# A change to a kernel

A Trainium2 kernel in raw Bass. Each change is traced through the code before it is run; then its result is given, and at the end why.

## The inputs

From the reference program:

~~~python
kernel_name = 'mk_gnn_resnorm_d2_gnn_r8_a479c0'
~~~

The reference program's inputs, by name, type and shape:

~~~text
x: float32 [1024, 768]
src: int32 [16384]
dst: int32 [16384]
L0_gnn_W1: float32 [768, 6144]
L0_gnn_a_src1: float32 [8, 768]
L0_gnn_a_dst1: float32 [8, 768]
L0_gnn_b1: float32 [6144]
L0_gnn_W2: float32 [6144, 768]
L0_gnn_a_src2: float32 [1, 768]
L0_gnn_a_dst2: float32 [1, 768]
L0_gnn_b2: float32 [768]
L1_gnn_W1: float32 [768, 768]
L1_gnn_b1: float32 [768]
L1_gnn_W2: float32 [768, 768]
L1_gnn_b2: float32 [768]
~~~

## The kernel

This version passes the check below. Parts that the changes do not touch are left out, as marked.

~~~python
import concourse.bass as bass
from concourse import mybir
from contextlib import ExitStack
F32 = mybir.dt.float32
F32R = mybir.dt.float32r
BF16 = mybir.dt.bfloat16
F16 = mybir.dt.float16
I16 = mybir.dt.int16
I32 = mybir.dt.int32
ALU = mybir.AluOpType
ACT = mybir.ActivationFunctionType
AX = mybir.AxisListType
P = 128
N = 1024
NB = N // P
# ... lines 16 to 18 left out
H = 8
E = 16384
ET = E // P
HALF = N // 2
# ... lines 23 to 32 left out
def split_products(nc, out, stationary, moving, first, last, grouped=True):
    (sh, sl), (mh, ml) = stationary, moving
    nc.tensor.matmul(out, sh, mh, start=first, stop=False, skip_group_check=not grouped)
    nc.tensor.matmul(out, sh, ml, start=False, stop=False, skip_group_check=not grouped)
    return nc.tensor.matmul(out, sl, mh, start=False, stop=last, skip_group_check=not grouped)
def gnn_resnorm(nc, x, src, dst, gat_w1, gat_a_src1, gat_a_dst1, gat_b1, gat_w2, gat_a_src2, gat_a_dst2, gat_b2,
                gcn_w1, gcn_b1, gcn_w2, gcn_b2, out):
    ctx = ExitStack()
    def sem(name):
        return nc.alloc_semaphore(name=name)
    with ctx:
        place = [SBUF_FROM]
        def sb(name, shape, dt, at=place):
            size = 2 if dt in (BF16, F16, I16) else 4
# ... lines 47 to 52 left out
        countT = sb("countT", [P, NB, N], I16)
# ... lines 54 to 66 left out
        banks = [psum[:, 512 * i:512 * (i + 1)] for i in range(8)]
# ... lines 68 to 75 left out
        def put(name, offset, shape, dt):
            size = 2 if dt in (BF16, F16, I16) else 4
            for n in shape[1:]:
                size *= n
            assert FREE + offset + size <= SBUF_TO, name
            return nc.alloc_sbuf_tensor_at(name, shape, dt, offset=FREE + offset)
        sxh = put("sxh", 0, [P, NB, D], F32R)
        sxl = put("sxl", 24576, [P, NB, D], F32R)
        cl = put("cl", 49152, [P, NB, HALF], F32R)
        ch = put("ch", 73792, [P, NB, HALF], F32R)
        x1 = put("x1", 139328, [P, NB, D], F32)
# ... lines 87 to 97 stand in the diff
    countT, ident, ones, ones_r = t["countT"], t["ident"], t["ones"], t["ones_r"]
    src_logit, src_logit02, dst_logit, bias1 = t["src_logit"], t["src_logit02"], t["dst_logit"], t["bias1"]
    dinv, gcn_bias1, many_i, a2_cols = t["dinv"], t["gcn_bias1"], t["many_i"], t["a2_cols"]
    logits_d, expo_d, dinv_d, mask_d, h2_d, h_d = (t[n] for n in ("logits_d", "expo_d", "dinv_d", "mask_d", "h2_d", "h_d"))
    x, gat_w1, gat_w2 = t["x"], t["gat_w1"], t["gat_w2"]
    logits2_d, x1_d = t["logits2_d"], t["x1_d"]
    x1, sxh, sxl, ch = t["x1"], t["sxh"], t["sxl"], t["ch"]
    xTh = put("xTh", 0, [P, FB, N], F32R)
# ... lines 106 to 114 left out
    a_bc = [put(f"a_bc{i}", 157696 + 4096 * i, [P, 2, CW], F32) for i in range(2)]
    staged = [put(f"staged{i}", 165888 + 2048 * i, [P, NB, P], BF16) for i in range(2)]
    lane_sums = put("lane_sums", 169984, [P, N], F32)
    ident_b = put("ident_b", 179200, [P, P], BF16)
    mask_late = put("mask_late", 174080, [P, 2, N], BF16)
    hot_key = [put("hot_key0", 86016, [P, SLOTS, NB * WD], BF16), put("hot_key1", 165888, [P, SLOTS, NB * WD], BF16)]
    hot_low = [put("hot_low0", 96256, [P, P, SLOTS], BF16), put("hot_low1", 176128, [P, P, SLOTS], BF16)]
    xr = put("xr", 102400, [P, NB, D], F32)
# ... lines 123 to 129 stand in the diff
    lane_i = put("lane_i", early + 9216, [P, NB * WD], I32)
    pair_i = put("pair_i", early + 11264, [NW, P], I32)
    win_i = put("win_i", early + 11776, [P, NW], I32)
    touchT = put("touchT", early + 12288, [NW, 2, P], F32)
    late = 184320
    key_f = put("key_f", late, [P, 2, P], F32)
    keyT = put("keyT", 182784, [P, 2 * P], F32)
# ... lines 137 to 144 stand in the diff
    range_i = put("range_i", late + 5376, [NW, 2], I32)
    small = 190464
    logit_parts = put("logit_parts", small, [P, NB, H, 2, 2], F32)
    logitT = put("logitT", small + 1024, [2 * NB, P], F32)
    dinvT = put("dinvT", small + 1536, [NB, P], F32)
    top = put("top", small + 2048, [P, HNB], F32)
    expo = put("expo", small + 2080, [P, 2, HNB], F32)
    deg = put("deg", small + 2176, [P, NB], F32)
# ... lines 153 to 196 left out
    moments = put("moments1", 100032, [P, NB, 2], F32)
    root = put("root1", 100096, [P, NB], F32)
    shift = put("shift1", 100128, [P, NB], F32)
    mask2 = put("mask2", 120832, [P, NB, N], BF16)
    a2_turned = [put("a2_turned0", 24576, [P, D], F32), put("a2_turned1", 12288, [P, D], F32)]
    turned = put("turned", 28672, [P, 2, HALF], F32)
    edges_in, rows_ready, const_g, const_v, const_c = (sem(n) for n in ("edges_in", "rows_ready", "const_g", "const_v", "const_c"))
    x_in = [sem(f"x_in{i}") for i in range(2)]
# ... lines 205 to 212 stand in the diff
    staged_done, staged_turned, deg_sum, mask_done = sem("staged_done"), sem("staged_turned"), sem("deg_sum"), sem("mask_done")
    mask_out = [sem(f"mask_out{i}") for i in range(2)]
    deg_step, root_done, dinv_done = sem("deg_step"), sem("root_done"), sem("dinv_done")
    dinvT_full, dinvT_done, dinv_out, many_full, many_done = (sem(n) for n in ("dinvT_full", "dinvT_done", "dinv_out", "many_full", "many_done"))
    w_in = [sem(f"w_in{i}") for i in range(2)]
    a_in = [sem(f"a_in{i}") for i in range(2)]
    w_hi, w0_lo, w_lo = sem("w_hi"), sem("w0_lo"), sem("w_lo")
    main_full, main_hi, main_lo, part_sum = sem("main_full"), sem("main_hi"), sem("main_lo"), sem("part_sum")
# ... lines 221 to 241 left out
    conv_sync, conv_gpsimd, conv_scalar, conv_vector, conv_tensor = graph_convolution(
        nc, put, banks, t, list(hot_ready + hot_free), agg_full, x1_normed, x1_out, sx_hi, sx_lo, bank_free, c_hi, c_loops)
# ... lines 244 to 250 left out
    def rest(c):
        return banks[3 * (c // 2) + 1][:, (c % 2) * REST:(c % 2 + 1) * REST]
    def row_parts(c):
        return ((0, 0, D),) if c % 2 == 0 else ((0, REST, CW), (CW, 0, REST))
    LOGITS2 = [(b, 0) for b in range(HNB)] + [(b, 1) for b in range(HNB)] + [(HNB, 0), (HNB + 1, 0), (HNB, 1), (HNB + 1, 1)] + \
              [(NB - 2, 0), (NB - 1, 0), (NB - 2, 1), (NB - 1, 1)]
    def logits2_by(b, k):
        return LOGITS2.index((b, k)) + 1
# ... lines 259 to 267 stand in the diff
    TURN_AT = {(4, 4): 0, (9, 2): 1, (10, 4): 2}
    TURNED_AT = {(4, 5): 0, (9, 3): 1, (10, 6): 2}
    SAVE_AT = {(4, 7): 0, (9, 5): 1, (11, 0): 2}
    SUMS_AT = [(5, 2), (5, 6), (6, 2), (6, 6)]
    DEG_PARTS = len(SUMS_AT)
    EXPONENTS_AT = [(7, 1), (8, 1), (10, 5)]
    def segments(q):
# ... lines 275 to 282 left out
            parts_before.append(parts_before[-1] + 2 * len(segments(q)))
    def mask_of(b):
        return mask[:, b, :] if b < HNB else mask_late[:, b % 2, :]
    def saved_steps(engine, g):
        q = ((g + 1) * P - 1) // CW
        for i in range(4):
            engine.wait_ge(h_saved[i], 16 * (2 * q + 2))
# ... lines 290 to 296 stand in the diff
            def load_weights(q):
                sp.dma_start(wr[q % 2][:, :, :], gat_w1[:, q * CW:(q + 1) * CW].rearrange("(f p) c -> p f c", p=P)).then_inc(w_in[q % 2], 16)
            def load_vectors(q):
                for k, name in enumerate(("gat_a_src1", "gat_a_dst1")):
                    sp.dma_start(a_bc[q % 2][:, k, :], t[name].rearrange("h c -> (h c)")[q * CW:(q + 1) * CW].partition_broadcast(P)).then_inc(a_in[q % 2], 16)
            def save_mask(b):
                sp.wait_ge(mask_done, 2 * b + 2)
# ... lines 304 to 330 left out
            sp.dma_start(edge_i[:, 0, :], t["src"].rearrange("(t p) -> t p", p=P)).then_inc(edges_in, 16)
            sp.dma_start(edge_i[:, 1, :], t["dst"].rearrange("(t p) -> t p", p=P)).then_inc(edges_in, 16)
# ... lines 333 to 339 left out
            for q in range(QN):
                for b in range(NB):
# ... lines 342 to 369 left out
                    if (q, b) == (5, 1):
                        sp.wait_ge(count_out, NW)
# ... lines 372 to 456 left out
            conv_sync(sp)
        @block.gpsimd
        def _(pool):
            nc.gpsimd.iota(lane_i[:, :], pattern=[[1, NB * WD]], base=0, channel_multiplier=0).then_inc(const_g, 1)
            nc.gpsimd.iota(pair_i[:, :], pattern=[[1, EP], [0, 2]], base=0, channel_multiplier=0).then_inc(const_g, 1)
            nc.gpsimd.iota(win_i[:, :], pattern=[[WD, NW]], base=0, channel_multiplier=0).then_inc(const_g, 1)
            nc.gpsimd.memset(ident[:, :], 0.0).then_inc(const_g, 1)
# ... lines 464 to 471 stand in the diff
                        pool.sem_clear(done)
                for b in (2 * (q - QM), 2 * (q - QM) + 1):
                    if 0 <= b < NB:
                        if b >= 2:
                            pool.wait_ge(staged_turned, b - 1)
                        nc.gpsimd.tensor_copy(staged[b % 2][:, :, :], countT[:, :, b * P:(b + 1) * P]).then_inc(staged_done, 1)
                i = (q + 1) % 2
                for f in range(FB):
                    pool.wait_ge(w_hi, FB * (q + 1) + f + 1)
                    nc.gpsimd.tensor_tensor(wl[i][:, f, :], wr[i][:, f, :], wh[i][:, f, :].bitcast(F32), ALU.subtract).then_inc(w_lo, 1)
# ... lines 482 to 491 left out
        def _(act):
            def weights_high(q, f):
                act.wait_ge(w_in[q % 2], 16 * (q // 2 + 1))
                nc.scalar.copy(wh[q % 2][:, f, :], wr[q % 2][:, f, :]).then_inc(w_hi, 1)
            def x_high(g):
                act.wait_ge(x_turned, g + 1)
                nc.scalar.copy(xTh[:, g % FB, (g // FB) * HALF:(g // FB + 1) * HALF], x_bank(g)[:, :]).then_inc(x_hi, 1)
# ... lines 499 to 503 left out
            nc.scalar.copy(key16[:, 0:P], banks[5][:, 0:P]).then_inc(key_out, 1)
            act.wait_ge(cols_full, 1)
            nc.scalar.copy(ident_b[:, :], ident[:, :]).then_inc(cols_done, 1)
            nc.scalar.copy(bias1[:, :], banks[4][:, 0:H * FB]).then_inc(cols_done, 1)
            nc.scalar.copy(a2_cols[:, :, :], banks[4][:, 256:256 + 2 * FB].rearrange("p (k c) -> p c k", k=2)).then_inc(cols_done, 1)
            nc.scalar.copy(gcn_bias1[:, :], banks[4][:, 256 + 2 * FB:256 + 3 * FB]).then_inc(cols_done, 1)
            for g in range(FB):
                if g == 0:
                    act.wait_ge(key_made, 2)
                x_high(g)
            for f in range(FB):
# ... lines 515 to 521 stand in the diff
                    act.wait_ge(h_saved[n % 4], 16 * (n // 4))
                nc.scalar.copy(st[n % 4][:, :, 0, :], banks[n % 6][:, :].rearrange("p (g c) -> p g c", g=4)).then_inc(main_hi, 1)
            def exponentials(v, i):
                if i == 0:
                    act.wait_ge(expo_in, 16 * (v + 1))
                if v * NB + i >= 2:
                    act.wait_ge(p_full, v * NB + i - 1)
                h = v % H
                nc.scalar.activation(e1[:, i % 2, :], expo_bc[:, 0, :], ACT.Exp, bias=src_logit[:, h, i:i + 1])
                nc.scalar.activation(e2[:, i % 2, :], expo_bc[:, 1, :], ACT.Exp, bias=src_logit02[:, h, i:i + 1]).then_inc(e_done, 1)
            def weight_high(v, i):
# ... lines 533 to 537 left out
                nc.scalar.copy(ph[v % 2][:, i, :], pf[:, i % 2, :]).then_inc(p_hi, 1)
            for q in range(QN):
                for b in range(NB):
# ... lines 541 to 551 left out
                    if q * NB + b in COUNT_AFTER:
                        count_leaves(COUNT_AFTER[q * NB + b])
# ... lines 554 to 571 left out
                    if (q, b) == (10, 2):
                        act.wait_ge(dinvT_full, 1)
                        nc.scalar.copy(dinvT[:, :], banks[7][0:NB, 0:P]).then_inc(dinvT_done, 1)
            weight_high(0, NB - 1)
            def second_high(g):
# ... lines 577 to 581 left out
                nc.scalar.copy(w2h[:, g % 3, :], w2r[:, g % 3, :]).then_inc(w2_hi, 1)
# ... lines 583 to 594 left out
            def leave_direct(c):
                nc.scalar.copy(rows[c // 2][:, c % 2, 0:CW], direct(c)[:, :]).then_inc(rows_out, 1)
            def leave_turned():
                for j in range(2):
                    for i in range(2):
                        nc.scalar.copy(rows[i][:, :, CW + j * P:CW + (j + 1) * P],
                                       banks[1 + 3 * j][:, 2 * i * P:(2 * i + 2) * P].rearrange("p (c n) -> p c n", c=2)).then_inc(rows_out, 1)
            def leave_rest(i):
                act.wait_ge(rows_turned, 1)
                nc.scalar.copy(rows[i][:, :, CW:D], banks[1 + 3 * i][:, :].rearrange("p (c f) -> p c f", c=2)).then_inc(rows_out, 1)
            def sum_high(v):
# ... lines 606 to 610 left out
                nc.scalar.copy(psum_h[:, :], psum_rows[:, :]).then_inc(sum_hi, 1)
            def early_high(b):
                act.wait_ge(h2_in[b // 2], 16)
                nc.scalar.copy(gh[0][:, b, 0:D], h2r[:, b, :]).then_inc(g_hi, 1)
# ... lines 615 to 692 left out
            def late_high(c):
                for to, at, n in row_parts(c):
                    last = nc.scalar.copy(gh[1][:, c, to:to + n], block_rows(c)[:, at:at + n])
# ... lines 696 to 708 left out
            for j in range(2):
                nc.scalar.copy(turned[:, j, :], banks[1 + 3 * j][:, :]).then_inc(rows_out, 1)
# ... lines 711 to 719 left out
            for c in (2, 3):
                for to, at, n in row_parts(c):
                    last = nc.scalar.copy(h2_late[:, c - 2, to:to + n], block_rows(c)[:, at:at + n])
                last.then_inc(late_out, 1)
            act.wait_ge(top2_sum, NB + HNB)
            nc.scalar.copy(logit_row[1][:, :], banks[6][:, :]).then_inc(row_out, 1)
            act.wait_ge(expo2_step, 7)
            for half in range(2):
                for i in range(NB + 1):
                    if i < NB:
                        if half == 1 and i == 0:
                            for k in range(2):
                                act.wait_ge(expo2_full, 3 + k)
                                nc.scalar.copy(expo_row[:, k, :], banks[7 - k][:, :]).then_inc(row_out, 1)
                            act.wait_ge(row_out, 3)
                        exponentials2(half, i)
                    if half == 1 and i == NB:
                        act.wait_ge(agg_full, HNB)
                        for j in range(NB):
                            counts_high(nc, ch, countT, 0, j).then_inc(c_hi, 1)
                    if i >= 1:
# ... lines 741 to 743 left out
                        nc.scalar.copy(p2h[half][:, i - 1, :], pfb[:, (i - 1) % 2, :]).then_inc(p_hi, 1)
# ... lines 745 to 753 left out
        def _(dve):
            nc.vector.memset(zero_b[:, :], 0.0).then_inc(hot_free[0], SLOTS)
            nc.vector.memset(ones[:, :], 1.0).then_inc(const_c, 1)
            dve.wait_ge(const_c, 1)
            nc.vector.tensor_copy(ones_r[:, :], ones[:, :]).then_inc(hot_free[1], SLOTS)
            nc.vector.memset(unlinked[:, :], -NOT_LINKED).then_inc(const_c, 1)
            nc.vector.memset(minus_one[:, :], -1.0).then_inc(const_c, 1)
            dve.wait_ge(const_g, 3)
            nc.vector.tensor_copy(lane[:, :], lane_i[:, :]).then_inc(const_v, 1)
            nc.vector.tensor_copy(upto[:, :], pair_i[:, :]).then_inc(const_v, 1)
            nc.vector.tensor_copy(win_f[:, :], win_i[:, :]).then_inc(const_v, 1)
            dve.wait_ge(const_v, 3)
            nc.vector.tensor_scalar(upto_end[:, :], upto[:, :], -1.0, float(EP), ALU.mult, ALU.add).then_inc(const_v, 1)
            dve.wait_ge(const_v, 4)
# ... lines 768 to 775 stand in the diff
            dve.wait_ge(key_int, 3)
            nc.vector.tensor_tensor(parts_i[:, 0, 0, :], parts_i[:, 0, 0, :], parts_i[:, 0, 1, :], ALU.add).then_inc(key_int, 1)
            dve.wait_ge(key_int, 5)
            nc.vector.tensor_tensor(key_f[:, 0, :], parts_i[:, 0, 0, :], parts_i[:, 1, 0, :], ALU.add).then_inc(key_made, 1)
            nc.vector.tensor_reduce(span[:, 0:1], edge_i[:, 1, :], AX.X, ALU.min).then_inc(span_done, 1)
            nc.vector.tensor_reduce(span[:, 1:2], edge_i[:, 1, :], AX.X, ALU.max).then_inc(span_done, 1)
            dve.wait_ge(span_done, 2)
            nc.vector.tensor_scalar(touch[:, 0, :], win_f[:, :], span[:, 0:1], float(-WD), ALU.subtract, ALU.is_gt).then_inc(span_done, 1)
            nc.vector.tensor_scalar(touch[:, 1, :], win_f[:, :], span[:, 1:2], None, ALU.is_le).then_inc(span_done, 1)
# ... lines 785 to 787 left out
            nc.vector.tensor_copy(keyT[:, 0:P], banks[6][:, 0:P]).then_inc(low_out, 1)
            dve.wait_ge(touch_full, 1)
            dve.wait_ge(const_v, 5)
            nc.vector.tensor_tensor(touchT[:, 0, :], banks[7][0:NW, 0:P], upto_end[0:NW, :], ALU.mult).then_inc(range_done, 1)
            nc.vector.tensor_tensor(touchT[:, 1, :], banks[7][0:NW, 0:P], upto[0:NW, :], ALU.mult).then_inc(range_done, 1)
# ... lines 793 to 796 left out
            nc.vector.tensor_scalar(range_f[:, 0:1], range_f[:, 0:1], FIRM / 2 + 1.0, -1.0, ALU.max, ALU.mult).then_inc(range_done, 1)
            dve.wait_ge(range_done, 5)
            nc.vector.tensor_scalar(range_f[:, 2:3], range_f[:, 0:1], float(EP), None, ALU.add).then_inc(range_done, 1)
            dve.wait_ge(range_done, 6)
            nc.vector.tensor_scalar(range_f[:, 3:4], range_f[:, 1:2], range_f[:, 2:3], FIRM / 2 + 1.0, ALU.subtract, ALU.max).then_inc(range_done, 1)
            dve.wait_ge(range_done, 7)
            nc.vector.tensor_scalar(range_f[:, 2:3], range_f[:, 2:3], 2.0, None, ALU.mult).then_inc(range_done, 1)
            dve.wait_ge(range_done, 8)
            nc.vector.tensor_copy(range_i[:, :], range_f[:, 2:4]).then_inc(range_done, 1)
            def x_low(g):
# ... lines 807 to 832 stand in the diff
                dve.wait_ge(w_hi, f + 1)
                nc.vector.tensor_tensor(wl[0][:, f, :], wr[0][:, f, :], wh[0][:, f, :].bitcast(F32), ALU.subtract).then_inc(w0_lo, 1)
            dve.wait_ge(range_done, 9)
            dve.wait_ge(low_out, 1)
            dve.wait_ge(key_out, 1)
            dve.wait_ge(lanes_made, 1)
            def logit_parts_of(q, b):
# ... lines 840 to 860 left out
            def logits_turned(m, bank):
# ... lines 862 to 864 left out
                nc.vector.tensor_copy(logitT[:, :], bank[0:2 * NB, 0:P]).then_inc(logitT_done, 1)
            def exponents(v, to):
# ... lines 867 to 872 left out
                for c in range(HNB):
                    if v * HNB + c:
                        dve.wait_ge(top_sum, v * HNB + c)
                    nc.vector.tensor_tensor_reduce(out=to, in0=row_bc[:, :], in1=mask[:, c, :], scale=1.0, scalar=LOWEST,
                                                   op0=ALU.subtract, op1=ALU.max, accum_out=top[:, c:c + 1]).then_inc(top_sum, 1)
# ... lines 878 to 886 left out
                nc.vector.tensor_tensor(expo[:, 0, :], ad, top[:, :], ALU.subtract).then_inc(expo_step, 1)
                nc.vector.scalar_tensor_tensor(out=expo[:, 1, :], in0=ad, scalar=SLOPE, in1=top[:, :], op0=ALU.mult, op1=ALU.subtract).then_inc(expo_step, 1)
            def weights(v, i):
# ... lines 890 to 897 left out
                nc.vector.scalar_tensor_tensor(out=pf[:, i % 2, :], in0=e1[:, i % 2, :], scalar=1.0,
                                               in1=countT[:, i, half * HALF:(half + 1) * HALF], op0=ALU.min, op1=ALU.mult).then_inc(p_full, 1)
            def weight_low(v, i):
                dve.wait_ge(p_hi, v * NB + i + 1)
                nc.vector.tensor_tensor(pl[v % 2][:, i, :], pf[:, i % 2, :], ph[v % 2][:, i, :].bitcast(F32), ALU.subtract).then_inc(p_lo, 1)
# ... lines 903 to 913 left out
            def sum_low(v):
                dve.wait_ge(sum_hi, v + 1)
                nc.vector.tensor_tensor(psum_l[:, :], psum_rows[:, :], psum_h[:, :].bitcast(F32), ALU.subtract).then_inc(sum_lo, 1)
            def second_low(g):
                dve.wait_ge(w2_hi, g + 1)
                nc.vector.tensor_tensor(w2l[:, g % 3, :], w2r[:, g % 3, :], w2h[:, g % 3, :].bitcast(F32), ALU.subtract).then_inc(w2_lo, 1)
            def inverse(v, bank):
# ... lines 921 to 923 left out
                nc.vector.reciprocal(rden[:, :], bank[:, :]).then_inc(rden_done, 1)
            for q in range(QN):
                for b in range(NB):
                    n = q * NB + b
                    logit_parts_of(q, b)
                    nc.vector.tensor_tensor(st[n % 4][:, :, 1, :], banks[n % 6][:, :].rearrange("p (g c) -> p g c", g=4),
                                            st[n % 4][:, :, 0, :].bitcast(F32), ALU.subtract).then_inc(main_lo, 1)
                    if q % 3 == 2 and b == NB - 1 and q < QN - 1:
                        logits_of(q // 3)
# ... lines 933 to 944 stand in the diff
                        dve.wait_ge(count_out, NW)
                        ts = slice(SUMS_AT.index((q, b)) * N // DEG_PARTS, (SUMS_AT.index((q, b)) + 1) * N // DEG_PARTS)
                        nc.vector.tensor_reduce(lane_sums[:, ts], countT[:, :, ts].rearrange("p s n -> p n s"), AX.X, ALU.add).then_inc(deg_sum, 1)
                    if (q, b) == (9, 5):
                        dve.wait_ge(deg_sum, DEG_PARTS + 1)
                        nc.vector.tensor_scalar(deg[:, :], banks[7][:, 0:NB], 1.0, None, ALU.add).then_inc(deg_step, 1)
                        dve.wait_ge(deg_step, 1)
# ... lines 952 to 989 left out
            def head_low(g):
                dve.wait_ge(h_hi, g + 1)
                nc.vector.scalar_tensor_tensor(out=hl[:, g % 3, :], in0=he[:, g % 2, :], scalar=1.0, in1=hh[:, g % 3, :].bitcast(F32),
                                               op0=ALU.subtract, op1=ALU.subtract).then_inc(h_lo, 1)
# ... lines 994 to 1021 left out
            def row_low(b):
# ... lines 1023 to 1032 left out
                for to, at, n in parts:
                    last = nc.vector.tensor_tensor(gl[b // HNB][:, b % HNB, to:to + n], row[:, at:at + n],
                                                   gh[b // HNB][:, b % HNB, to:to + n].bitcast(F32), ALU.subtract)
                last.then_inc(g_lo, 1)
            def top_of_early(b):
# ... lines 1038 to 1043 left out
                nc.vector.tensor_tensor_reduce(out=junk2[b % 2][:, 0:HALF], in0=logit_row[0][:, :], in1=mask2[:, b, 0:HALF], scale=1.0, scalar=LOWEST,
                                               op0=ALU.subtract, op1=ALU.max, accum_out=top_early[:, b:b + 1]).then_inc(top2_sum, 1)
            def top_of_all(b):
# ... lines 1047 to 1056 left out
                nc.vector.tensor_tensor_reduce(out=junk2[b % 2][:, 0:HALF], in0=row, in1=mask2[:, b, HALF:N], scale=1.0, scalar=LOWEST,
                                               op0=ALU.subtract, op1=ALU.max, accum_out=top2[:, b:b + 1]).then_inc(top2_sum, 1)
            def exponents2(half):
# ... lines 1060 to 1070 left out
                nc.vector.tensor_tensor(expo2[:, half, 0, :], ad, top2[:, bs], ALU.subtract).then_inc(expo2_step, 1)
                nc.vector.scalar_tensor_tensor(out=expo2[:, half, 1, :], in0=ad, scalar=SLOPE, in1=top2[:, bs], op0=ALU.mult, op1=ALU.subtract).then_inc(expo2_step, 1)
# ... lines 1073 to 1187 left out
            def weights2(half, i):
# ... lines 1189 to 1196 left out
                nc.vector.scalar_tensor_tensor(out=pfb[:, i % 2, :], in0=e1b[:, i % 2, :], scalar=1.0,
                                               in1=countT[:, i, half * HALF:(half + 1) * HALF], op0=ALU.min, op1=ALU.mult).then_inc(p_full, 1)
            def weight_low2(half, i):
                dve.wait_ge(p_hi, LATER + half * NB + i + 1)
                nc.vector.tensor_tensor(p2l[half][:, i, :], pfb[:, i % 2, :], p2h[half][:, i, :].bitcast(F32), ALU.subtract).then_inc(p_lo, 1)
            def bank_out(b):
# ... lines 1203 to 1209 left out
                for i, bank in enumerate((left, right)):
                    cs = slice(i * HC, (i + 1) * HC)
                    nc.vector.scalar_tensor_tensor(out=x1[:, b, cs], in0=bank[:, 0:HC], scalar=rden2[:, b:b + 1], in1=x1[:, b, cs],
# ... lines 1213 to 1228 left out
            def scaled_low(b):
                dve.wait_ge(sx_hi, b + 1)
                nc.vector.scalar_tensor_tensor(out=sxl[:, b, :], in0=x1[:, b, :], scalar=dinv[:, b:b + 1], in1=sxh[:, b, :].bitcast(F32),
                                               op0=ALU.mult, op1=ALU.subtract).then_inc(sx_lo, 1)
# ... lines 1233 to 1277 left out
            for c in range(HNB):
                loops_high(nc, ch, countT, ident, 0, c).then_inc(c_loops, 1)
# ... lines 1280 to 1289 left out
        def _(pe):
# ... lines 1291 to 1295 left out
            nc.tensor.transpose(banks[7][0:NW, 0:P], touch[:, 0, :], ident[:, :]).then_inc(touch_full, 1)
# ... lines 1297 to 1302 left out
            def turn_x(g):
# ... lines 1304 to 1313 left out
                if g >= FB + 4:
                    pe.wait_ge(x_lo, g - 3)
                for j in range(4):
                    last = nc.tensor.matmul(x_bank(g)[:, j * P:(j + 1) * P], xr[:, 4 * half + j, f * P:(f + 1) * P], ident[:, :],
                                            start=(j == 0), stop=(j == 3), is_transpose=True, skip_group_check=True)
                last.then_inc(x_turned, 1)
            def count(w, pairs):
# ... lines 1321 to 1337 stand in the diff
            pe.wait_ge(x_lo, FB)
            pe.wait_ge(w_hi, FB)
            for q in range(QN):
                if q >= 1:
                    pe.wait_ge(w_lo, FB * q)
                for b in range(NB):
                    n = q * NB + b
                    if n == 4:
# ... lines 1346 to 1353 left out
                        for f in range(FB):
                            pe.wait_ge(w0_lo, f + 1)
                            last = nc.tensor.matmul(banks[0][:, :], xTh[:, f, bs], wl[0][:, f, :], start=False, stop=(f == FB - 1))
                    for f in range(FB) if n else ():
                        last = split_products(nc, banks[n % 6][:, :], (xTh[:, f, bs], xTl[:, f, bs]), (wh[q % 2][:, f, :], wl[q % 2][:, f, :]),
                                              f == 0, f == FB - 1)
                    last.then_inc(main_full, 1)
# ... lines 1361 to 1371 stand in the diff
                        if m == 0:
                            pe.wait_ge(logitT_done, 1)
                        else:
                            pe.wait_ge(mask_done, 2 * m)
                        for s in range(NB):
                            last = nc.tensor.matmul(banks[6 + s // 4][:, (s % 4) * P:(s % 4 + 1) * P], staged[m % 2][:, s, :], ident_b[:, :],
                                                    start=True, stop=True)
# ... lines 1379 to 1385 left out
                    if (q, b) in TURN_AT:
                        m = TURN_AT[(q, b)]
                        pe.wait_ge(logit_sum, 3 * m + 3)
                        if m == 0:
                            pe.wait_ge(count_out, NW)
# ... lines 1391 to 1416 left out
            def project_turned(u, k):
# ... lines 1418 to 1420 left out
                first, final = u % H == 0 and k == 0, u % H == H - 1 and k == FB - 1
                if first and u:
                    pe.wait_ge(rows_out, 10)
                for j in range(2):
                    fs = slice(CW + j * P, CW + (j + 1) * P)
                    last = split_products(nc, banks[1 + 3 * j][:, :], (w2h[:, g % 3, fs], w2l[:, g % 3, fs]), (hh[:, g % 3, :], hl[:, g % 3, :]),
                                          first, final, grouped=False)
                if final:
                    last.then_inc(turn_full, 1)
            def project_direct(u, k, blocks):
                g = u * FB + k
                first, final = u % H == 0 and k == 0, u % H == H - 1 and k == FB - 1
                for c in blocks:
                    bs = slice(c * P, (c + 1) * P)
                    last = split_products(nc, direct(c)[:, :], (hh[:, g % 3, bs], hl[:, g % 3, bs]), (w2h[:, g % 3, 0:CW], w2l[:, g % 3, 0:CW]),
                                          first, final, grouped=False)
# ... lines 1437 to 1448 left out
            def sum_weights(v, bank):
                pe.wait_ge(sum_lo, v + 1)
                nc.tensor.matmul(bank[:, :], ones_r[:, :], psum_h[:, :], start=True, stop=False)
                nc.tensor.matmul(bank[:, :], ones_r[:, :], psum_l[:, :], start=False, stop=True).then_inc(den_full, 1)
# ... lines 1453 to 1495 left out
            def spread(bank, c, column):
                return nc.tensor.transpose(bank[:, c * P:(c + 1) * P], column.to_broadcast([P, P]), ident[:, :])
            def keep_clock(bank, n):
                for i in range(n):
                    nc.tensor.matmul(bank[:, :], gh[0][:, 0, 0:P], gh[0][:, 0, 0:HALF], start=True, stop=True, skip_group_check=True)
# ... lines 1501 to 1513 left out
            many_linked = pe.value_load(many_i[0:1, 0:1], min_val=0, max_val=N * NB)
# ... lines 1515 to 1557 left out
def normalise(nc, dve, row, stats, moments, root, n, added, step, root_done):
# ... lines 1559 to 1568 left out
    nc.vector.tensor_scalar(row, row, moments[:, 0:1], root, ALU.subtract, ALU.mult).then_inc(step, 1)
def counts_high(nc, high, countT, half, i):
    return nc.scalar.copy(high[:, i, :], countT[:, i, half * HALF:(half + 1) * HALF])
def loops_high(nc, high, countT, ident, half, c):
    i = half * HNB + c
    return nc.vector.tensor_tensor(high[:, i, c * P:(c + 1) * P], countT[:, i, i * P:(i + 1) * P], ident[:, :], ALU.add)
def counts_low(nc, dve, low, high, countT, ident, half, number, step, done):
    for i in range(NB):
        c = i - half * HNB
        loops = 0 <= c < HNB
        nc.vector.tensor_tensor(low[:, i, :], countT[:, i, half * HALF:(half + 1) * HALF], high[:, i, :].bitcast(F32),
                                ALU.subtract).then_inc(step if loops else done, 1)
# ... lines 1581 to 1584 left out
def graph_convolution(nc, put, banks, t, spare, x1_agg, x1_normed, x1_out, sx_hi, sx_lo, bank_free, ch_hi, ch_loops):
    countT, ident, dinv, gcn_bias1 = t["countT"], t["ident"], t["dinv"], t["gcn_bias1"]
# ... lines 1587 to 1658 left out
    def gpsimd(pool):
# ... lines 1660 to 1662 left out
        for i in range(NB):
            count = rows[:, i % HNB, 0:HALF]
            if i >= HNB:
                pool.wait_ge(c0_lo, i - HNB + 1)
            nc.gpsimd.tensor_copy(count, countT[:, i, 0:HALF]).then_inc(c0_step, 1)
            pool.wait_ge(c0_step, 2 * i + 1 if i < HNB else HNB + i + 1)
            low = nc.gpsimd.tensor_tensor(cl[:, i, :], count, ch[:, i, :].bitcast(F32), ALU.subtract)
# ... lines 1670 to 1680 left out
    def scalar(act):
        def chunk_high(g):
# ... lines 1683 to 1688 left out
            nc.scalar.copy(wh[:, g % PARTS, :], wr[:, g % RAW, :]).then_inc(w_hi, 1)
        for half in range(2):
            for f in range(FB):
# ... lines 1692 to 1694 left out
                nc.scalar.copy(yh[:, f, :], yf[:, f % 2, :]).then_inc(y_hi, 1)
# ... lines 1696 to 1704 left out
            if half == 0:
                act.wait_ge(c0_lo, NB)
                for i in range(NB):
                    counts_high(nc, ch, countT, 1, i).then_inc(c_hi, 1)
            for s in range(FB + PARTS, CH):
                chunk_high(half * CH + s)
            if half == 1:
                act.wait_ge(row_done[0], HNB)
                act.wait_ge(row_done[1], HNB)
                for b in range(HNB):
                    nc.scalar.copy(xh[:, b, :], rows[:, b, :]).then_inc(rows_hi, 1)
# ... lines 1716 to 1723 left out
        for i in range(NB):
            counts_high(nc, ch2, countT, 0, i).then_inc(c_hi, 1)
# ... lines 1726 to 1729 left out
    def vector(dve):
        def chunk_low(g):
# ... lines 1732 to 1734 left out
            nc.vector.tensor_tensor(wl[:, g % PARTS, :], wr[:, g % RAW, :], wh[:, g % PARTS, :].bitcast(F32), ALU.subtract).then_inc(w_lo, 1)
        for half in range(2):
            hs = slice(half * HALF, (half + 1) * HALF)
            for f in range(FB + 1):
# ... lines 1739 to 1748 left out
                if f >= 1:
                    dve.wait_ge(y_hi, half * FB + f)
                    nc.vector.tensor_tensor(yl[:, f - 1, :], yf[:, (f - 1) % 2, :], yh[:, f - 1, :].bitcast(F32), ALU.subtract).then_inc(y_lo, 1)
# ... lines 1752 to 1754 left out
            for k in range(FB):
                dve.wait_ge(h_out, half * FB + k + 1)
                nc.vector.tensor_tensor(hl[:, k, :], hf[:, k % 2, :], hh[:, k, :].bitcast(F32), ALU.subtract).then_inc(h_lo, 1)
                if k + PARTS < CH:
                    chunk_low(half * CH + k + PARTS)
            if half == 0:
                dve.wait_ge(c_hi, NB)
                for c in range(HNB):
                    loops_high(nc, ch, countT, ident, 1, c).then_inc(c_loops, 1)
                dve.wait_ge(c_loops, HNB)
                dve.wait_ge(c0_lo, NB)
                counts_low(nc, dve, cl, ch, countT, ident, 1, 0, c_step, c_lo)
            for s in range(FB + PARTS, CH):
                chunk_low(half * CH + s)
            if half == 1:
                for b in range(HNB):
                    dve.wait_ge(rows_hi, b + 1)
                    nc.vector.tensor_tensor(xl[:, b, :], rows[:, b, :], xh[:, b, :].bitcast(F32), ALU.subtract).then_inc(rows_lo, 1)
            for c in range(HNB):
# ... lines 1774 to 1776 left out
                else:
                    for i in range(2):
                        cs = slice(i * HC, (i + 1) * HC)
                        dve.wait_ge(rows_hi, HNB + 2 * c + i + 1)
                        nc.vector.scalar_tensor_tensor(out=xl[:, HNB + c, cs], in0=banks[2 * c + i][:, 0:HC], scalar=dinv[:, HNB + c:HNB + c + 1],
                                                       in1=xh[:, HNB + c, cs].bitcast(F32), op0=ALU.mult, op1=ALU.subtract).then_inc(rows_lo, 1)
        dve.wait_ge(c_hi, 2 * NB)
        for c in range(HNB):
            loops_high(nc, ch2, countT, ident, 0, c).then_inc(c_loops, 1)
        dve.wait_ge(c_loops, 2 * HNB)
        counts_low(nc, dve, cl2, ch2, countT, ident, 0, 1, c_step, c_lo)
# ... lines 1788 to 1813 left out
        for i in range(2):
            cs = slice(i * HC, (i + 1) * HC)
            nc.vector.tensor_scalar(x1[:, b, cs], x1[:, b, cs], moments[:, b, 0:1], root[:, b:b + 1], ALU.subtract, ALU.mult).then_inc(norm_step, 1)
    def tensor(pe, many):
        pe.wait_ge(ch_hi, NB)
        pe.wait_ge(ch_loops, HNB)
        for group in ((0, 1, 2, 3), (4, 5)):
            for b in range(NB):
# ... lines 1822 to 1824 left out
                for f in group:
# ... lines 1826 to 1828 left out
                    nc.tensor.matmul(banks[f][:, :], xh[:, b, fs], ch[:, b, :], start=(b == 0), stop=False, skip_group_check=True)
                    if b < NB - 1:
                        nc.tensor.matmul(banks[f][:, :], xl[:, b, fs], ch[:, b, :], start=False, stop=False, skip_group_check=True)
            with pe.If(many > 0):
                pe.wait_ge(c0_lo, NB)
                for f in group:
                    for b in range(NB):
                        nc.tensor.matmul(banks[f][:, :], xh[:, b, f * P:(f + 1) * P], cl[:, b, :], start=False, stop=False, skip_group_check=True)
            for f in group:
                nc.tensor.matmul(banks[f][:, :], xl[:, NB - 1, f * P:(f + 1) * P], ch[:, NB - 1, :], start=False, stop=True,
                                 skip_group_check=True).then_inc(y_full, 1)
        for half in range(2):
# ... lines 1841 to 1843 left out
            for f in range(FB) if half else ():
                bank = banks[f % 2]
# ... lines 1846 to 1850 left out
                for b in range(NB):
                    nc.tensor.matmul(bank[:, :], xh[:, b, fs], ch[:, b, :], start=(b == 0), stop=False)
                with pe.If(many > 0):
                    pe.wait_ge(c_lo, NB)
                    for b in range(NB):
                        nc.tensor.matmul(bank[:, :], xh[:, b, fs], cl[:, b, :], start=False, stop=False)
                for b in range(NB):
                    last = nc.tensor.matmul(bank[:, :], xl[:, b, fs], ch[:, b, :], start=False, stop=(b == NB - 1))
# ... lines 1859 to 1894 left out
        for n in range(NB):
# ... lines 1896 to 1906 left out
            for i, bank in enumerate(pair):
                cs = slice(i * HC, (i + 1) * HC)
                for s in range(NB):
                    if n == 0:
                        pe.wait_ge(rows_hi, s + 1 if s < HNB else HNB + 2 * (s - HNB) + 2)
                    nc.tensor.matmul(bank[:, 0:HC], high[:, s, bs], xh[:, s, cs], start=(s == 0), stop=False)
                with pe.If(many > 0):
                    pe.wait_ge(c_lo, NB * (1 + n // HNB))
                    for s in range(NB):
                        nc.tensor.matmul(bank[:, 0:HC], low[:, s, bs], xh[:, s, cs], start=False, stop=False)
                for s in range(NB):
                    if n == 0:
                        pe.wait_ge(rows_lo, s + 1 if s < HNB else HNB + 2 * (s - HNB) + 2)
                    last = nc.tensor.matmul(bank[:, 0:HC], high[:, s, bs], xl[:, s, cs], start=False, stop=(s == NB - 1))
# ... lines 1921 to 1941 left out
~~~

## The check

Each version is built for the chip and then run in the instruction-level simulator with its race detector on. The run must end, and the outputs must be finite and agree with the reference within bounds. A version can fail by a data race, a semaphore race, a deadlock, NaN or inf, wrong values, a read of memory that it has not written, or a refusal by the build. The simulator fills memory that was never written with NaN and refuses most reads of bytes that still belong to an earlier tile.

## Change 1, to the kernel above

~~~diff
--- before.py
+++ after.py
@@ -87,11 +87,11 @@
         graph_and_layers(nc, sem, put, psum, banks, locals())
 CW = 512
 QN = H * D // CW
-WD = 64
+WD = 32
 NW = N // WD
-TG = 8
-FIRM = 8
+FIRM = 4
 SLOTS = FIRM + 2
+HOT_SEMS = 16
 EP = ET // 2
 U = 2 * H
 def graph_and_layers(nc, sem, put, psum, banks, t):
@@ -123,7 +123,7 @@
     early = 24576
     edge_i = put("edge_i", early, [P, 2, P], I32)
     parts_i = put("parts_i", early + 1024, [P, 2, 2, P], I32)
-    lanes = put("lanes", 180224, [P, P, TG], I16)
+    lanes = put("lanes", 180224, [P, P, FIRM], I16)
     key16 = put("key16", 182272, [P, 2 * P], I16)
     rows_in = put("rows_in", early + 7168, [H * FB, P], F32)
     small_in = put("small_in", early + 7680, [FB, 3, P], F32)
@@ -137,8 +137,8 @@
     upto = put("upto", late + 2048, [NW, P], F32)
     upto_end = put("upto_end", late + 2560, [NW, P], F32)
     touch = put("touch", late + 3072, [P, 2, NW], F32)
-    win_f = put("win_f", late + 3200, [P, NW], F32)
-    lane = put("lane", late + 3264, [P, NB * WD], F16)
+    win_f = put("win_f", late + 3328, [P, NW], F32)
+    lane = put("lane", late + 3456, [P, NB * WD], F16)
     zero_b = put("zero_b", late + 4288, [P, 512], BF16)
     span = put("span", late + 5312, [P, 2], F32)
     range_f = put("range_f", late + 5344, [NW, 4], F32)
@@ -205,8 +205,9 @@
     key_int, key_made, keyT_full, low_out, key_out = (sem(n) for n in ("key_int", "key_made", "keyT_full", "low_out", "key_out"))
     span_done, touch_full, range_done = sem("span_done"), sem("touch_full"), sem("range_done")
     low_hot, lanes_made = sem("low_hot"), sem("lanes_made")
-    hot_ready = [sem(f"hot_ready{w}") for w in range(NW)]
-    hot_free = [sem(f"hot_free{w}") for w in range(NW)]
+    hot_ready = [sem(f"hot_ready{w}") for w in range(HOT_SEMS)]
+    hot_free = [sem(f"hot_free{w}") for w in range(HOT_SEMS)]
+    hot_cleared = sem("hot_cleared")
     count_full, count_out = sem("count_full"), sem("count_out")
     cols_full, cols_done = sem("cols_full"), sem("cols_done")
     x_turned, x_hi, x_lo = sem("x_turned"), sem("x_hi"), sem("x_lo")
@@ -259,9 +260,8 @@
     STEPS = QN * NB
     XG = 2 * FB
     X_AFTER = {0: range(FB, FB + 4), 1: range(FB + 4, XG)}
-    HOT_A = {2 * w + 1: w for w in range(NW)}
-    HOT_B = {2 * w + 2: w for w in range(NW)}
-    COUNT_AFTER = {2 * w + 4: w for w in range(NW)}
+    HOT_AT = {w + 1: w for w in range(NW)}
+    COUNT_AFTER = {w + 3: w for w in range(NW)}
     QM = 5
     BLOCK_AT = {(QM + b // 2, 1 + 4 * (b % 2)): b for b in range(NB)}
     MASK_AT = {(QM + b // 2, 3 + 4 * (b % 2)): b for b in range(NB)}
@@ -290,7 +290,7 @@
     def x_bank(g):
         return banks[g if g < FB else (6, 7, 4, 5, 6, 7)[g - FB]]
     def count_bank(w):
-        return banks[6 + w % 2]
+        return banks[6 + w % 2][:, 0:NB * WD]
     with nc.Block() as block:
         @block.sync
         def _(sp):
@@ -464,8 +464,13 @@
             pool.wait_ge(const_g, 4)
             nc.gpsimd.affine_select(out=ident[:, :], in_=ident[:, :], compare_op=ALU.not_equal, fill=1.0, base=0,
                                     pattern=[[-1, P]], channel_multiplier=1).then_inc(const_g, 1)
-            nc.gpsimd.iota(lanes[:, :, :], pattern=[[1, P], [0, TG]], base=0, channel_multiplier=0).then_inc(lanes_made, 1)
+            nc.gpsimd.iota(lanes[:, :, :], pattern=[[1, P], [0, FIRM]], base=0, channel_multiplier=0).then_inc(lanes_made, 1)
             for q in range(QN - 1):
+                if q in (2, 3):
+                    pool.wait_ge(count_out, 8 * (q - 1))
+                    for w in range(8 * (q - 2), 8 * (q - 1)):
+                        pool.sem_clear(hot_ready[w % HOT_SEMS]).then_inc(hot_cleared, 1)
+                        pool.sem_clear(hot_free[w % HOT_SEMS]).then_inc(hot_cleared, 1)
                 if q == QM:
                     pool.wait_ge(count_out, NW)
                     for done in hot_ready + hot_free:
@@ -515,7 +520,7 @@
                 weights_high(0, f)
             def count_leaves(w):
                 act.wait_ge(count_full, w + 1)
-                nc.scalar.copy(countT[:, :, w * WD:(w + 1) * WD], count_bank(w)[:, :].rearrange("p (s d) -> p s d", s=NB)).then_inc(count_out, 1)
+                nc.scalar.copy(countT[:, :, w * WD:(w + 1) * WD], count_bank(w).rearrange("p (s d) -> p s d", s=NB)).then_inc(count_out, 1)
             def main_high(n):
                 act.wait_ge(main_full, n + 1)
                 if n >= 4:
@@ -768,8 +773,8 @@
             nc.vector.tensor_scalar(upto[:, :], upto[:, :], 1.0, None, ALU.add).then_inc(const_v, 1)
             dve.wait_ge(edges_in, 32)
             nc.vector.tensor_scalar(parts_i[:, 1, 1, :], edge_i[:, 0, :], P - 1, None, ALU.bitwise_and).then_inc(key_int, 1)
-            nc.vector.tensor_scalar(parts_i[:, 0, 0, :], edge_i[:, 1, :], 6, 9, ALU.logical_shift_right, ALU.logical_shift_left).then_inc(key_int, 1)
-            nc.vector.tensor_scalar(parts_i[:, 0, 1, :], edge_i[:, 0, :], 7, 6, ALU.logical_shift_right, ALU.logical_shift_left).then_inc(key_int, 1)
+            nc.vector.tensor_scalar(parts_i[:, 0, 0, :], edge_i[:, 1, :], 5, 8, ALU.logical_shift_right, ALU.logical_shift_left).then_inc(key_int, 1)
+            nc.vector.tensor_scalar(parts_i[:, 0, 1, :], edge_i[:, 0, :], 7, 5, ALU.logical_shift_right, ALU.logical_shift_left).then_inc(key_int, 1)
             nc.vector.tensor_scalar(parts_i[:, 1, 0, :], edge_i[:, 1, :], WD - 1, None, ALU.bitwise_and).then_inc(key_int, 1)
             dve.wait_ge(key_int, 1)
             nc.vector.tensor_copy(key_f[:, 1, :], parts_i[:, 1, 1, :]).then_inc(key_made, 1)
@@ -807,26 +812,25 @@
                 dve.wait_ge(x_hi, g + 1)
                 ns = slice((g // FB) * HALF, (g // FB + 1) * HALF)
                 nc.vector.tensor_tensor(xTl[:, g % FB, ns], x_bank(g)[:, :], xTh[:, g % FB, ns].bitcast(F32), ALU.subtract).then_inc(x_lo, 1)
-            def hot_some(w, first, js):
-                for j in js:
-                    nc.vector.tensor_scalar(hot_key[w % 2][:, j, :], lane[:, :], keyT[:, bass.ds(first + j, 1)], float(-NB * WD * w),
-                                            ALU.subtract, ALU.is_equal).then_inc(hot_ready[w], 1)
-            def hot_begin(w, first):
+            def hot(w):
+                first = dve.value_load(range_i[w:w + 1, 0:1], min_val=0, max_val=ET - SLOTS)
+                pairs = dve.value_load(range_i[w:w + 1, 1:2], min_val=FIRM // 2 + 1, max_val=EP)
+                if w >= HOT_SEMS and w % 8 == 0:
+                    dve.wait_ge(hot_cleared, HOT_SEMS * (w // 8 - 1))
                 if w >= 2:
                     dve.wait_ge(count_full, w - 1)
                 nc.vector.tensor_tensor(hot_low[w % 2][:, :, 0:FIRM], lanes[:, :, :],
-                                        key16[:, bass.ds(first, FIRM)].unsqueeze(1).to_broadcast([P, P, FIRM]), ALU.is_equal).then_inc(hot_ready[w], 1)
-                hot_some(w, first, range(FIRM // 2))
-            def hot_end(w, first):
-                hot_some(w, first, range(FIRM // 2, FIRM))
-                pairs = dve.value_load(range_i[w:w + 1, 1:2], min_val=FIRM // 2 + 1, max_val=EP)
+                                        key16[:, bass.ds(first, FIRM)].unsqueeze(1).to_broadcast([P, P, FIRM]), ALU.is_equal).then_inc(hot_ready[w % HOT_SEMS], 1)
+                for j in range(FIRM):
+                    nc.vector.tensor_scalar(hot_key[w % 2][:, j, :], lane[:, :], keyT[:, bass.ds(first + j, 1)], float(-NB * WD * w),
+                                            ALU.subtract, ALU.is_equal).then_inc(hot_ready[w % HOT_SEMS], 1)
                 with dve.Fori(FIRM // 2, pairs) as q:
-                    dve.wait_ge(hot_free[w], q * 2 + 2)
+                    dve.wait_ge(hot_free[w % HOT_SEMS], q * 2 + 2)
                     nc.vector.tensor_tensor(hot_low[w % 2][:, :, FIRM:SLOTS], lanes[:, :, 0:2],
-                                            key16[:, bass.ds(q * 2 + first, 2)].unsqueeze(1).to_broadcast([P, P, 2]), ALU.is_equal).then_inc(hot_ready[w], 1)
+                                            key16[:, bass.ds(q * 2 + first, 2)].unsqueeze(1).to_broadcast([P, P, 2]), ALU.is_equal).then_inc(hot_ready[w % HOT_SEMS], 1)
                     for j in range(2):
                         nc.vector.tensor_scalar(hot_key[w % 2][:, FIRM + j, :], lane[:, :], keyT[:, bass.ds(q * 2 + first + j, 1)], float(-NB * WD * w),
-                                                ALU.subtract, ALU.is_equal).then_inc(hot_ready[w], 1)
+                                                ALU.subtract, ALU.is_equal).then_inc(hot_ready[w % HOT_SEMS], 1)
             for g in range(FB):
                 x_low(g)
             for f in range(FB):
@@ -933,12 +937,8 @@
                     if q == 0 and b in X_AFTER:
                         for g in X_AFTER[b]:
                             x_low(g)
-                    if n in HOT_B:
-                        hot_end(HOT_B[n], first)
-                    if n in HOT_A:
-                        w = HOT_A[n]
-                        first = dve.value_load(range_i[w:w + 1, 0:1], min_val=0, max_val=ET - SLOTS)
-                        hot_begin(w, first)
+                    if n in HOT_AT:
+                        hot(HOT_AT[n])
                     if (q, b) in TURNED_AT:
                         logits_turned(TURNED_AT[(q, b)], banks[6])
                     if (q, b) in SUMS_AT:
@@ -1321,17 +1321,19 @@
                 bank = count_bank(w)
                 if w >= 2:
                     pe.wait_ge(count_out, w - 1)
+                if HOT_SEMS <= w + 2 < NW and w % 8 == 6:
+                    pe.wait_ge(hot_cleared, HOT_SEMS * ((w + 2) // 8 - 1))
                 for j in range(FIRM):
-                    pe.wait_ge(hot_ready[w], j + 2)
-                    mm = nc.tensor.matmul(bank[:, :], hot_low[w % 2][:, :, j], hot_key[w % 2][:, j, :],
+                    pe.wait_ge(hot_ready[w % HOT_SEMS], j + 2)
+                    mm = nc.tensor.matmul(bank, hot_low[w % 2][:, :, j], hot_key[w % 2][:, j, :],
                                           start=(j == 0), stop=False, skip_group_check=True)
-                    if j == 0 and 2 <= w + 1 < NW:
-                        mm.then_inc(hot_free[w + 1], SLOTS)
+                    if j == 0 and w + 2 < NW:
+                        mm.then_inc(hot_free[(w + 2) % HOT_SEMS], SLOTS)
                 with pe.Fori(FIRM // 2, pairs) as q:
                     for j in range(2):
-                        pe.wait_ge(hot_ready[w], q * 3 + (j - 1))
-                        nc.tensor.matmul(bank[:, :], hot_low[w % 2][:, :, FIRM + j], hot_key[w % 2][:, FIRM + j, :],
-                                         start=False, stop=False, skip_group_check=True).then_inc(hot_free[w], 1)
+                        pe.wait_ge(hot_ready[w % HOT_SEMS], q * 3 + (j + 1))
+                        nc.tensor.matmul(bank, hot_low[w % 2][:, :, FIRM + j], hot_key[w % 2][:, FIRM + j, :],
+                                         start=False, stop=False, skip_group_check=True).then_inc(hot_free[w % HOT_SEMS], 1)
                 nc.tensor.matmul(bank[:, 0:P], zero_b[:, 0:P], zero_b[:, 0:P], start=False, stop=True, skip_group_check=True).then_inc(count_full, 1)
             for g in range(FB):
                 turn_x(g)
@@ -1361,11 +1363,11 @@
                     if n in X_AFTER:
                         for g in X_AFTER[n]:
                             turn_x(g)
+                    if n in COUNT_AFTER:
+                        count(COUNT_AFTER[n], pairs)
                     if n + 1 in COUNT_AFTER:
                         w = COUNT_AFTER[n + 1]
                         pairs = pe.value_load(range_i[w:w + 1, 1:2], min_val=FIRM // 2 + 1, max_val=EP)
-                    if n in COUNT_AFTER:
-                        count(COUNT_AFTER[n], pairs)
                     if (q, b) in BLOCK_AT:
                         m = BLOCK_AT[(q, b)]
                         pe.wait_ge(staged_done, m + 1)
~~~

### Trace

1. Hunks in order.
 - Constants: WD 32, so NW = 1024/32 = 32. FIRM 4, SLOTS 6, HOT_SEMS 16. TG is gone.
 - `lanes` becomes [P, P, 4] I16.
 - `win_f` and `lane` move.
 - `hot_ready`/`hot_free` become 16 each, and `hot_cleared` is new.
 - HOT_AT is w+1 and COUNT_AFTER is w+3.
 - `count_bank` is cut to 256 columns.
 - Pool clears semaphores at q = 2 and 3.
 - The ACT copy follows `count_bank`.
 - The key shifts change.
 - `hot(w)` merges begin and end.
 - PE `count` gets a new wait, a new `hot_free` target, and j+1 in the loop wait.
 - PE's `value_load` moves behind `count`.

2. Space.
 - `touch` is 2·32·4 = 256 B: late+3072..3328. `win_f` is 128 B: ..3456. `lane` is 256·2 = 512 B: ..3968, below `zero_b` at 4288.
 - `lanes` is 1024 B: 180224..181248, below `key16` at 182272.
 - `pair_i` is still 512 B per partition. `win_i` ends at early+11904, below `touchT` at early+12288.
 - `hot_key` shrinks to 3072 B and `hot_low` to 1536 B.
 - `range_f` and `range_i` grow only in partitions, to 32. No new overlap is seen.

3. Key arithmetic.
 - The key is (dst>>5)<<8 + (src>>7)<<5 + (dst&31), at most 7936+224+31 = 8191, exact in fp32.
 - The test is `lane - key == -256*w`, so lane = 32·s + d. At w = 31 it is -7936.
 - ACT rearranges 256 columns as (s d), s = 8, d = 32, into `countT[:, :, 32w:32w+32]`. The layouts agree.
 - `lane` is at most 255, exact in F16.

4. Dynamic ranges.
 - The pair distance is clamped to at least FIRM/2+1 = 3, so first ≤ 2·61 = 122 = ET-SLOTS.
 - Pairs are 3..64. The builder's worst slice is 2·63+122+2 = 250, inside 256 columns of `key16` and `keyT`.
 - Extra tiles pulled in by the clamp match no lane of a window they do not belong to, so they add zero.

5. Do the `hot_ready` thresholds match?
 - First part: 1 low plus 4 keys = 5. PE waits for 2, 3, 4, 5.
 - Loop q = 2: low makes 6, keys 7 and 8. PE waits `q * 3 + (j + 1)` = 7, 8.
 - Last trip q = pairs-1: PE waits 3·pairs-1, and the total is 5+3(pairs-2) = 3·pairs-1. They match exactly.

6. `hot_free`.
 - Indices 0 and 1 get 6 from the DVE start instructions. Index w+2 gets 6 from `count(w)` at j = 0.
 - DVE waits `q*2+2`: 6 at q = 2, 8 at q = 3, where PE has added 2.
 - Can the j = 0 increment release slots 4 and 5 while `count(w)` still reads them? `hot(w+2)` first runs `dve.wait_ge(count_full, w' - 1)` with w' = w+2, which is w+1. That comes from the closing matmul of `count(w)`, and matmuls complete in program order. The early release is harmless.

7. Clears.
 - Pool at q = 2 waits for count_out 8, clears indices 0..7, and `hot_cleared` is 16. At q = 3 it waits for 16, clears 8..15, and reaches 32.
 - DVE at w = 16 waits 16·(2-1) = 16; at w = 24 it waits 32.
 - PE's first increment of a reused index is `hot_free[0]` in `count(14)`: 14%8 = 6, w+2 = 16, wait 16. In `count(22)`, w+2 = 24, wait 32. Both precede the increment.
 - Are old users finished? count_out 8 implies count_full 8, so PE's loop increments for windows 0..7 are complete. PE waited for the full `hot_ready` total of each, which DVE reaches only after its last `hot_free` wait. The +6 increments on indices 2..7 came from counts 0..5, and those on 8..15 from counts 6..13, under 16. The clear is ordered both ways.
 - At QM, count_out 32 covers windows 16..31 before all 32 are cleared. The spare list keeps its length of 32.

8. Deadlock through Pool?
 - PE `count(14)` is at n = 17, in q = 2, after `w_lo` 12, so Pool has finished its q = 1 work. Pool then needs window 7, counted at n = 10.
 - `count(22)` is at n = 25, after `w_lo` 18. Pool then needs window 15, counted at n = 18.
 - DVE `hot(16)` at n = 17 and `hot(24)` at n = 25 have the same support. Pool at q = 2 withholds `w_lo` for q = 3 only until n = 10 is done. No cycle.

9. Deadlock between DVE and PE?
 - With pairs > 3, `hot(w)` at n = w+1 waits for `count(w)` at PE n = w+3. `count(w)` needs count_out w-1, from ACT at n = w+1.
 - PE's main n = w+3 reuses the bank of n = w-3, already drained. ACT at w+3 needs `st` of w-1 saved, already lowered.
 - The old code blocked from 2w+2 to 2w+4, the same distance of two.
 - `count(1)` is at n = 4, behind a left-out block for n == 4. All 12 `x_low` calls precede `hot(0)` at DVE n = 1, so an x wait there would be satisfied; the block itself is not visible.

10. Bank 6 at n = 3: `count(0)` now precedes the n == 4 block, and bank 6 last held `x_bank(10)`. DVE's `x_low(10)` waits for ACT's `x_hi` and precedes `hot(0)` in the strictly FIFO VectorE queue; PE waits for `hot_ready[0]` ≥ 2 first. Bank 7 for `count(1)` closes likewise. Afterwards `count_out, w - 1` guards both banks, and the last count at n = 34 precedes TURN_AT at n = 36.

11. PE's registers.
 - At n = 3 `count(0)` uses the value loaded at n = 2, then w = 1 is loaded for n = 4. At n = 34 nothing more is loaded. The moved block keeps the right value.
 - Is `range_i` written by n = 2? PE waited for x_lo ≥ 8 in `turn_x(11)`. DVE issues `x_low(7)` after `dve.wait_ge(range_done, 9)`. It is written.
 - Loads per engine double. How `value_load` frees registers is not visible, and the Trainium skill does not say.

12. Operand checks.
 - `bank` is already an access pattern, and the 256-column output fits a bank. `start` on j = 0 clears the bits for the bank. The closing zero matmul covers columns 0..127 and adds zero.
 - `sem_clear(...).then_inc` is a new form on Pool; the printed code otherwise clears without an increment. Nothing printed forbids it.
 - `hot_key1` is first written at n = 2 instead of 3. Any early tenants of those bytes would be in left-out lines.

13. Weighing. Counts, thresholds, clears and layout all agree. The riskiest new access is the reuse of the semaphores for windows 16..31, closed by `pe.wait_ge(hot_cleared, ...)` in counts 14 and 22 and by the matching wait in `hot`. Register use and the semaphore total remain unseen build risks. The forecast is a pass.

Verdict before the run: it passes the check (chance of passing: 77 in 100).

### Result

The version passed the check. It also gave the right result on a Trainium2 chip.

## Why change 1 passed

A near version deadlocked:

~~~text
DeadlockException: Deadlock detected!
simulate(): machine quiescent with 12 timeline(s) still parked — deadlock:
  Core 0: ACT waits for PE, PE waits for ACT.
  The program has branches, so an instruction said to be still to come may never run.
  Core 0: ACT is stuck at I-1912 (TensorCopy, kernel.py:523): count_full (Sem150) is 9 and must be >= 10. PE I-11877 (Matmult, kernel.py:1337) would add 1, but comes 5 instructions after I-11870, where PE is stuck; 22 more instructions would add to it.
[cut]
~~~

From that version to this one:

~~~diff
--- before.py
+++ after.py
@@ -1364,9 +1364,9 @@
                         for g in X_AFTER[n]:
                             turn_x(g)
+                    if n in COUNT_AFTER:
+                        count(COUNT_AFTER[n], pairs)
                     if n + 1 in COUNT_AFTER:
                         w = COUNT_AFTER[n + 1]
                         pairs = pe.value_load(range_i[w:w + 1, 1:2], min_val=FIRM // 2 + 1, max_val=EP)
-                    if n in COUNT_AFTER:
-                        count(COUNT_AFTER[n], pairs)
                     if (q, b) in BLOCK_AT:
                         m = BLOCK_AT[(q, b)]
~~~

The easiest thing to break is the Python name `pairs` in the PE stream. COUNT_AFTER is now `w + 3`, so for n = 3 to 33 both `n in COUNT_AFTER` and `n + 1 in COUNT_AFTER` hold. At n = 3, `count(COUNT_AFTER[n], pairs)` now takes window 0's value, and only afterwards does `pe.value_load` rebind `pairs` for window 1. The old `2 * w + 4` never made n and n + 1 both keys, and that spacing protected the old order.

The near version loads first, so windows 0 to 30 loop with the next window's bound while DVE's `hot(w)` uses its own. The rule, from the code: both loops of a window must run equally often. With a larger PE bound, `pe.wait_ge(hot_ready[w % HOT_SEMS], q * 3 + (j + 1))` asks for increments that DVE never makes.

The message fits. `count_full` is 9, so PE is inside `count(9)`, short of its closing matmul, and the 22 further increments are windows 10 to 31. PE is likely parked on `hot_ready[9]` with window 10's larger bound. The wait at I-11870 is not named, and the summary says PE waits for ACT, so that detail is inferred.

The trace in hindsight. The forecast was right. Step 11 decided it: `count(0)` uses the value loaded at n = 2, and the load for w = 1 follows. Steps 5 and 6 supply the matching counts that need this: 3·pairs-1 on `hot_ready`, and 6 then 8 on `hot_free`. The trace did not say what the opposite order would do.

The result settles the open doubts of steps 11 to 13: the doubled `value_load` calls, the semaphore total and `sem_clear(...).then_inc` all build and run. Steps 9 and 12 left the n == 4 block and any early tenants of `hot_key1` to unprinted lines; the pass shows no fault there under the check.

To carry over. When a schedule change makes consecutive steps both consume and preload a loop bound held in one name, check at the first overlapping step that the use comes before the reload, and that both engines' loops for that window take the same bound.
